# A change to a kernel

A Trainium2 kernel in raw Bass. Each change is traced through the code before it is run; then its result is given, and at the end why.

## The inputs

From the reference program:

~~~python
kernel_name = 'mk_dlrm_tower_d1_rec_r8_a4b44a'
~~~

The reference program's inputs, by name, type and shape:

~~~text
dense_ctx: float32 [512, 16]
ids: int32 [512, 32]
tbl_0: float32 [1000, 16]
tbl_1: float32 [12500, 16]
tbl_2: float32 [1250, 16]
tbl_3: float32 [12500, 16]
tbl_4: float32 [12500, 16]
tbl_5: float32 [1000, 16]
tbl_6: float32 [1250, 16]
tbl_7: float32 [1000, 16]
tbl_8: float32 [125000, 16]
tbl_9: float32 [125000, 16]
tbl_10: float32 [12500, 16]
tbl_11: float32 [12500, 16]
tbl_12: float32 [125000, 16]
tbl_13: float32 [1250, 16]
tbl_14: float32 [1250, 16]
tbl_15: float32 [12500, 16]
tbl_16: float32 [125000, 16]
tbl_17: float32 [1250, 16]
tbl_18: float32 [12500, 16]
tbl_19: float32 [12500, 16]
tbl_20: float32 [1250, 16]
tbl_21: float32 [1250, 16]
tbl_22: float32 [1000, 16]
tbl_23: float32 [1000, 16]
tbl_24: float32 [1250, 16]
tbl_25: float32 [12500, 16]
tbl_26: float32 [1000, 16]
tbl_27: float32 [1250, 16]
tbl_28: float32 [125000, 16]
tbl_29: float32 [1000, 16]
tbl_30: float32 [1000, 16]
tbl_31: float32 [12500, 16]
W_top1: float32 [272, 512]
b_top1: float32 [512]
W_top2: float32 [512, 256]
b_top2: float32 [256]
W_top3: float32 [256, 1]
L0_rec_W0: float32 [128, 1024]
L0_rec_b0: float32 [128]
L0_rec_W1: float32 [128, 2048]
L0_rec_b1: float32 [128]
L0_rec_W2: float32 [128, 2048]
L0_rec_b2: float32 [128]
~~~

## The kernel

This version passes the check below.

~~~python
from contextlib import ExitStack
import concourse.bass as bass
from concourse import mybir
F32 = mybir.dt.float32
F32R = mybir.dt.float32r
I32 = mybir.dt.int32
ALU = mybir.AluOpType
ACT = mybir.ActivationFunctionType
AX_X = mybir.AxisListType.X
P = 128
FIELDS = 32
EMB = 16
HALF = 64
COLS = 512
SAMPLES = COLS // EMB
QUARTER = P // FIELDS
LOOKUPS = SAMPLES // QUARTER
PAIR_TILES = FIELDS // 2 // QUARTER
ROWS = FIELDS + FIELDS // 2
REST = 3 * FIELDS
CROSS_TILES = FIELDS * HALF // P
UNIT = 2
UNITS = CROSS_TILES // UNIT
UNITS0 = PAIR_TILES // UNIT
KINDS = "PSPSPSPP"
SPLIT_UNITS = [k for k in range(UNITS) if KINDS[k] != "P"]
PLAIN_UNITS = [k for k in range(UNITS) if KINDS[k] == "P"]
SPLITS = len(SPLIT_UNITS)
PLAINS = len(PLAIN_UNITS)
PLAIN_RING = 4
WHOLE_RING = 3
PSUM_RING = 2
SPLIT_RING = 5
LAG = 2
LOW_LAG = 3
XREP_PARTS = 2
def kind_of(layer, c, k, chunks):
    if layer == 2 and c == chunks - 1 and KINDS[k] == "D":
        return "S"
    return KINDS[k]
def cin_tower(nc, ids, table, w0a, w0b, w0_rest, w1, w2, biases, dense,
              top1, top1_bias, top2, top2_bias, top3, out):
    chunks = ids.shape[1] // LOOKUPS - 1
    batch = chunks * SAMPLES
    hidden1 = top1.shape[1]
    hidden2 = top2.shape[2]
    tiles1 = hidden1 // P
    tiles2 = hidden2 // P
    assert chunks >= 4 and batch <= COLS
    assert tiles1 == 2 * PSUM_RING and tiles2 <= 2
    x0_dram = nc.dram_tensor("x0_rows", (chunks, ROWS, COLS), F32, kind="Internal").ap()
    plain_no, split_no, whole_no, psum_no = {}, {}, {}, {}
    def number_layer0(c):
        for k in range(UNITS0):
            plain_no[0, c, k] = len(plain_no)
    def number_cross(layer, c):
        for k in range(UNITS):
            kind = kind_of(layer, c, k, chunks)
            if kind == "P":
                plain_no[layer, c, k] = len(plain_no)
            else:
                split_no[layer, c, k] = len(split_no)
                numbers = whole_no if kind == "S" else psum_no
                numbers[layer, c, k] = len(numbers)
    number_layer0(0)
    for c in range(chunks):
        number_cross(1, c)
        if c + 1 < chunks:
            number_layer0(c + 1)
        number_cross(2, c)
    plains_to = {(2, c): plain_no[2, c, PLAIN_UNITS[-1]] + 1 for c in range(chunks)}
    splits_to = {(i, c): split_no[i, c, SPLIT_UNITS[-1]] + 1 for i in (1, 2) for c in range(chunks)}
    with ExitStack() as ctx:
        def sb(name, shape, dt=F32):
            return ctx.enter_context(nc.sbuf_tensor(name, shape, dt))
        def ps(name, cols):
            return ctx.enter_context(nc.psum_tensor(name, [P, cols], F32))
        def sem(name):
            return ctx.enter_context(nc.semaphore(name))
        idx_local = sb("idx_local", [P, (chunks + 1) * LOOKUPS], I32)
        idx = sb("idx", [P, chunks, LOOKUPS], I32)
        gathered = sb("gathered", [P, 2, LOOKUPS * EMB])
        rot = sb("rot", [P, PAIR_TILES + 1, COLS])
        rest_rot = sb("rest_rot", [FIELDS, 2, COLS])
        xrep = sb("xrep", [P, 2, CROSS_TILES, COLS])
        z_plain = sb("z_plain", [P, PLAIN_RING, UNIT, COLS])
        z_whole = sb("z_whole", [P, WHOLE_RING, UNIT, COLS])
        z_high = sb("z_high", [P, SPLIT_RING, UNIT, COLS], F32R)
        z_low = sb("z_low", [P, SPLIT_RING, UNIT, COLS], F32R)
        rest_whole = sb("rest_whole", [FIELDS, COLS])
        rest_parts = sb("rest_parts", [REST, COLS], F32R)
        kept01 = sb("kept01", [P, 2, COLS])
        kept2 = sb("kept2", [P, COLS])
        w0_sb = sb("w0_sb", [P, PAIR_TILES, P])
        w0b_sb = sb("w0b_sb", [P, PAIR_TILES, P])
        w_plain = [None] + [sb(f"w{i}_plain", [P, PLAINS, UNIT, P]) for i in (1, 2)]
        w_low = [None] + [sb(f"w{i}_low", [P, SPLITS, UNIT, P], F32R) for i in (1, 2)]
        w_high = [None] + [sb(f"w{i}_high", [P, SPLITS, UNIT, P], F32R) for i in (1, 2)]
        w_rest = sb("w_rest", [REST, P])
        w_rest_parts = sb("w_rest_parts", [REST, P], F32R)
        bias_sb = sb("bias_sb", [P, 3])
        sums01 = sb("sums01", [P, batch])
        sums2 = sb("sums2", [P, batch])
        top1_bias_sb = sb("top1_bias_sb", [P, tiles1])
        top2_bias_sb = sb("top2_bias_sb", [P, tiles2])
        top3_sb = sb("top3_sb", [P, tiles2])
        out_sb = sb("out_sb", [1, batch])
        dense_sb = sb("dense_sb", [EMB, batch])
        top1d_sb = sb("top1d_sb", [EMB, hidden1])
        staging = z_whole[:].rearrange("p r u n -> p (r u n)")[:, 0:2 * SPLITS * UNIT * P]
        staging = staging.rearrange("p (l j t n) -> p l j t n", l=2, j=SPLITS, t=UNIT)
        w_whole = [None, staging[:, 0], staging[:, 1]]
        spare = xrep[:, 0, :, :].rearrange("p j n -> p (j n)")
        top1_sb = spare[:, 0:2 * hidden1].rearrange("p (t n) -> p t n", t=2)
        top2_sb = spare[:, 2 * hidden1:2 * hidden1 + tiles1 * hidden2].rearrange("p (t n) -> p t n", t=tiles1)
        hid1 = z_plain[:].rearrange("p r u n -> p (r u) n")[:, 0:tiles1, 0:batch]
        hid2 = z_plain[:].rearrange("p r u n -> p (r u) n")[:, tiles1:tiles1 + tiles2, 0:batch]
        y = [ps("y0", COLS), ps("y1", COLS)]
        h = [ps("h0", COLS), ps("h1", COLS)]
        z_psum = ps("z_psum", PSUM_RING * UNIT * COLS)[:].rearrange("p (r u n) -> p r u n", r=PSUM_RING, u=UNIT)
        mlp = [z_psum[:, t // UNIT, t % UNIT, :] for t in range(tiles1)]
        def y_of(layer, c):
            if layer == 0:
                group = 3 * c - 1 if c else 0
            elif layer == 1:
                group = 3 * c + 1
            else:
                group = 3 * c + 3 if c + 1 < chunks else 3 * c + 2
            return y[group % 2]
        ids_loaded = sem("ids_loaded")
        w0_loaded = sem("w0_loaded")
        w_loaded = [None, sem("w1_loaded"), sem("w2_loaded")]
        bias_loaded = sem("bias_loaded")
        dense_loaded = sem("dense_loaded")
        top_loaded = sem("top_loaded")
        idx_ready = sem("idx_ready")
        rows_gathered = [sem("rows_gathered_a"), sem("rows_gathered_b")]
        x0_stored = [sem("x0_stored_a"), sem("x0_stored_b")]
        rest_loaded = sem("rest_loaded")
        rot_loaded = [sem(f"rot_loaded{k}") for k in range(UNITS0)]
        xrep_loaded = [[sem(f"xrep_loaded_{'ab'[u]}{q}") for q in range(XREP_PARTS)] for u in range(2)]
        w0_folded = sem("w0_folded")
        w_high_ready = sem("w_high_ready")
        w_low_ready = sem("w_low_ready")
        plain_made = sem("plain_made")
        plain_used = sem("plain_used")
        split_made = sem("split_made")
        high_made = sem("high_made")
        low_made_pool = sem("low_made_pool")
        low_made_dve = sem("low_made_dve")
        split_used = sem("split_used")
        rest_made = sem("rest_made")
        rest_high = sem("rest_high")
        rest_low = sem("rest_low")
        rest_used = sem("rest_used")
        h_ready = [sem("h0_ready"), sem("h1_ready")]
        kept_ready = [sem("kept0_ready"), sem("kept1_ready"), sem("kept2_ready")]
        kept01_summed = sem("kept01_summed")
        kept2_summed = sem("kept2_summed")
        hid1_acc = sem("hid1_acc")
        hid1_ready = sem("hid1_ready")
        hid2_acc = sem("hid2_acc")
        hid2_ready = sem("hid2_ready")
        score_acc = sem("score_acc")
        score_ready = sem("score_ready")
        out_stored = sem("out_stored")
        block = ctx.enter_context(nc.Block())
        @block.sync
        def _(sp):
            sp.dma_start(idx_local[:], ids).then_inc(ids_loaded, 16)
            sp.dma_start(w0_sb[:], w0a).then_inc(w0_loaded, 16)
            sp.dma_start(w0b_sb[:], w0b).then_inc(w0_loaded, 16)
            for part in range(3):
                sp.dma_start(w_rest[FIELDS * part:FIELDS * (part + 1), :], w0_rest).then_inc(w0_loaded, 16)
            sp.dma_start(bias_sb[:], biases).then_inc(bias_loaded, 16)
            for layer, w in ((1, w1), (2, w2)):
                sp.dma_start(w_whole[layer], w[:, PLAINS:UNITS]).then_inc(w_loaded[layer], 16)
                sp.dma_start(w_plain[layer][:], w[:, 0:PLAINS]).then_inc(w_loaded[layer], 16)
            sp.dma_start(dense_sb[:], dense).then_inc(dense_loaded, 16)
            sp.dma_start(top1d_sb[:], top1[2 * P:2 * P + EMB, :]).then_inc(dense_loaded, 16)
            def store_x0(c):
                u = c % 2
                sp.wait_ge(rows_gathered[u], 16 * LOOKUPS * (c // 2 + 1))
                rows = x0_dram[c].rearrange("f (s n) -> (f s) n", s=QUARTER)
                sp.dma_start(rows[0:P, :], gathered[:, u, :]).then_inc(x0_stored[u], 16)
                sp.dma_start(rows[P:ROWS * QUARTER, :], gathered[0:P // 2, u, :]).then_inc(x0_stored[u], 16)
            def load_rot(c):
                sp.wait_ge(x0_stored[c % 2], 32 * (c // 2 + 1))
                if c:
                    sp.wait_ge(rest_made, c)
                    sp.wait_ge(plain_made, plain_no[0, c - 1, UNITS0 - 1] + 1)
                at = x0_dram[c]
                def window(first_row, *dims):
                    return bass.AP(tensor=at.tensor, offset=at[first_row:first_row + 1, :].offset,
                                   ap=[[COLS * step, count] for step, count in dims] + [[1, COLS]])
                sp.dma_start(rest_rot[:], window(0, (1, FIELDS), (FIELDS // 2, 2))).then_inc(rest_loaded, 16)
                sp.dma_start(rot[:, 0, :], window(0, (1, FIELDS), (0, QUARTER))).then_inc(rot_loaded[0], 16)
                for k in range(UNITS0):
                    sp.dma_start(rot[:, 1 + UNIT * k:1 + UNIT * (k + 1), :],
                                 window(UNIT * k, (1, FIELDS), (PAIR_TILES, QUARTER), (1, UNIT))
                                 ).then_inc(rot_loaded[k], 16)
            def load_xrep(c):
                u = c % 2
                if c >= 2:
                    sp.wait_ge(plain_made, plains_to[2, c - 2])
                    sp.wait_ge(split_made, splits_to[2, c - 2])
                per = CROSS_TILES // XREP_PARTS
                for q in range(XREP_PARTS):
                    for half in range(2):
                        win = x0_dram[c][2 * per * q + half:2 * per * q + half + 1, :]
                        src = bass.AP(tensor=win.tensor, offset=win.offset,
                                      ap=[[0, HALF], [2 * COLS, per], [1, COLS]])
                        sp.dma_start(xrep[HALF * half:HALF * (half + 1), u, per * q:per * (q + 1), :],
                                     src).then_inc(xrep_loaded[u][q], 16)
            for c in range(chunks):
                store_x0(c)
                load_rot(c)
                load_xrep(c)
            sp.dma_start(top1_bias_sb[:], top1_bias).then_inc(top_loaded, 16)
            sp.dma_start(top2_bias_sb[:], top2_bias).then_inc(top_loaded, 16)
            sp.dma_start(top3_sb[:], top3).then_inc(top_loaded, 16)
            sp.wait_ge(plain_made, plains_to[2, chunks - 2])
            sp.wait_ge(split_made, splits_to[2, chunks - 2])
            sp.dma_start(top1_sb, top1[0:2 * P, :].rearrange("(t p) n -> p t n", t=2)).then_inc(top_loaded, 16)
            sp.dma_start(top2_sb, top2).then_inc(top_loaded, 16)
            sp.wait_ge(score_ready, 1)
            sp.dma_start(out, out_sb[:]).then_inc(out_stored, 16)
            sp.wait_ge(out_stored, 16)
        @block.gpsimd
        def _(pool):
            def gather(c, q):
                u = c % 2
                if q == 0 and c >= 2:
                    pool.wait_ge(x0_stored[u], 32 * (c // 2))
                nc.gpsimd.indirect_dma_start(
                    out=gathered[:, u, q * EMB:(q + 1) * EMB], out_offset=None, in_=table,
                    in_offset=bass.IndirectOffsetOnAxis(ap=idx[:, c, q:q + 1], axis=0),
                ).then_inc(rows_gathered[u], 16)
            def make_rest_low(c):
                pool.wait_ge(rest_high, 3 * c + 1)
                nc.gpsimd.tensor_tensor(out=rest_parts[0:FIELDS, :], in0=rest_whole[:],
                                        in1=rest_parts[0:FIELDS, :].bitcast(F32),
                                        op=ALU.subtract).then_inc(rest_low, 1)
            def make_lows(layer, c):
                for k in SPLIT_UNITS:
                    if kind_of(layer, c, k, chunks) == "S":
                        no = split_no[layer, c, k]
                        pool.wait_ge(high_made, no + 1)
                        nc.gpsimd.tensor_tensor(out=z_low[:, no % SPLIT_RING, :, :],
                                                in0=z_whole[:, whole_no[layer, c, k] % WHOLE_RING, :, :],
                                                in1=z_high[:, no % SPLIT_RING, :, :].bitcast(F32),
                                                op=ALU.subtract).then_inc(low_made_pool, 1)
            pool.wait_ge(ids_loaded, 16)
            starts = idx_local[:, chunks * LOOKUPS:(chunks + 1) * LOOKUPS]
            nc.gpsimd.tensor_tensor(out=idx[:],
                                    in0=idx_local[:, 0:chunks * LOOKUPS].rearrange("p (c q) -> p c q", c=chunks),
                                    in1=starts.unsqueeze(1).to_broadcast([P, chunks, LOOKUPS]),
                                    op=ALU.add).then_inc(idx_ready, 1)
            pool.wait_ge(idx_ready, 1)
            for c in range(2):
                for q in range(LOOKUPS):
                    gather(c, q)
            make_rest_low(0)
            for c in range(chunks):
                make_lows(1, c)
                if c + 1 < chunks:
                    make_rest_low(c + 1)
                if c + 2 < chunks:
                    for q in range(LOOKUPS):
                        gather(c + 2, q)
                make_lows(2, c)
        @block.vector
        def _(dve):
            def make_rest(c):
                dve.wait_ge(rest_loaded, 16 * (c + 1))
                if c:
                    dve.wait_ge(rest_low, c)
                    dve.wait_ge(rest_high, 3 * c)
                nc.vector.tensor_tensor(out=rest_whole[:], in0=rest_rot[:, 1, :],
                                        in1=rest_rot[:, 0, :], op=ALU.mult).then_inc(rest_made, 1)
            def make_layer0(c):
                for k in range(UNITS0):
                    no = plain_no[0, c, k]
                    dve.wait_ge(rot_loaded[k], (32 if k == 0 else 16) * (c + 1))
                    if no >= PLAIN_RING:
                        dve.wait_ge(plain_used, no - PLAIN_RING + 1)
                    nc.vector.tensor_tensor(
                        out=z_plain[:, no % PLAIN_RING, :, :],
                        in0=rot[:, 1 + UNIT * k:1 + UNIT * (k + 1), :],
                        in1=rot[:, 0:1, :].to_broadcast([P, UNIT, COLS]),
                        op=ALU.mult).then_inc(plain_made, 1)
            def multiply(layer, c, k, to):
                return nc.vector.tensor_tensor(
                    out=to, in0=xrep[:, c % 2, UNIT * k:UNIT * (k + 1), :],
                    in1=h[layer - 1][:].unsqueeze(1).to_broadcast([P, UNIT, COLS]), op=ALU.mult)
            def make_unit(layer, c, k):
                kind = kind_of(layer, c, k, chunks)
                if kind == "P":
                    no = plain_no[layer, c, k]
                    if no >= PLAIN_RING:
                        dve.wait_ge(plain_used, no - PLAIN_RING + 1)
                    multiply(layer, c, k, z_plain[:, no % PLAIN_RING, :, :]).then_inc(plain_made, 1)
                elif kind == "S":
                    at = whole_no[layer, c, k]
                    if at >= WHOLE_RING:
                        dve.wait_ge(low_made_pool, at - WHOLE_RING + 1)
                    multiply(layer, c, k, z_whole[:, at % WHOLE_RING, :, :]).then_inc(split_made, 1)
                else:
                    at = psum_no[layer, c, k]
                    if at >= PSUM_RING:
                        dve.wait_ge(low_made_dve, at - PSUM_RING + 1)
                    multiply(layer, c, k, z_psum[:, at % PSUM_RING, :, :]).then_inc(split_made, 1)
            def make_low(layer, c, k):
                no = split_no[layer, c, k]
                dve.wait_ge(high_made, no + 1)
                nc.vector.tensor_tensor(out=z_low[:, no % SPLIT_RING, :, :],
                                        in0=z_psum[:, psum_no[layer, c, k] % PSUM_RING, :, :],
                                        in1=z_high[:, no % SPLIT_RING, :, :].bitcast(F32),
                                        op=ALU.subtract).then_inc(low_made_dve, 1)
            def make_layer(layer, c):
                dve.wait_ge(h_ready[layer - 1], 2 * (c + 1))
                for k in range(UNITS):
                    if layer == 1 and k % (UNITS // XREP_PARTS) == 0:
                        dve.wait_ge(xrep_loaded[c % 2][k // (UNITS // XREP_PARTS)], 32 * (c // 2 + 1))
                    make_unit(layer, c, k)
                    if k >= LAG and kind_of(layer, c, k - LAG, chunks) == "D":
                        make_low(layer, c, k - LAG)
                for k in range(UNITS - LAG, UNITS):
                    if kind_of(layer, c, k, chunks) == "D":
                        make_low(layer, c, k)
            def sum_kept01(c):
                dve.wait_ge(kept_ready[0], c + 1)
                dve.wait_ge(kept_ready[1], c + 1)
                nc.vector.tensor_reduce(out=sums01[:, c * SAMPLES:(c + 1) * SAMPLES],
                                        in_=kept01[:, c % 2, :].rearrange("p (s e) -> p s e", e=EMB),
                                        axis=AX_X, op=ALU.add).then_inc(kept01_summed, 1)
            def sum_kept2(c):
                dve.wait_ge(kept_ready[2], c + 1)
                nc.vector.tensor_reduce(out=sums2[:, c * SAMPLES:(c + 1) * SAMPLES],
                                        in_=kept2[:].rearrange("p (s e) -> p s e", e=EMB),
                                        axis=AX_X, op=ALU.add).then_inc(kept2_summed, 1)
            dve.wait_ge(w0_loaded, 16 * 5)
            nc.vector.tensor_tensor(out=w0_sb[:], in0=w0_sb[:], in1=w0b_sb[:], op=ALU.add).then_inc(w0_folded, 1)
            dve.wait_ge(w_high_ready, 1)
            nc.vector.tensor_tensor(out=w_rest_parts[2 * FIELDS:REST, :], in0=w_rest[2 * FIELDS:REST, :],
                                    in1=w_rest_parts[2 * FIELDS:REST, :].bitcast(F32),
                                    op=ALU.subtract).then_inc(w_low_ready, 1)
            for layer in (1, 2):
                for j in range(SPLITS):
                    dve.wait_ge(w_high_ready, 1 + (layer - 1) * SPLITS + j + 1)
                    nc.vector.tensor_tensor(out=w_low[layer][:, j, :, :],
                                            in0=w_whole[layer][:, j, :, :],
                                            in1=w_high[layer][:, j, :, :].bitcast(F32),
                                            op=ALU.subtract).then_inc(w_low_ready, 1)
            make_rest(0)
            make_layer0(0)
            for c in range(chunks):
                make_layer(1, c)
                if c + 1 < chunks:
                    make_rest(c + 1)
                    make_layer0(c + 1)
                if c:
                    sum_kept01(c - 1)
                    sum_kept2(c - 1)
                make_layer(2, c)
            sum_kept01(chunks - 1)
            sum_kept2(chunks - 1)
            dve.wait_ge(score_acc, 1)
            nc.vector.tensor_copy(out_sb[:], y[0][0:1, 0:batch]).then_inc(score_ready, 1)
        @block.tensor
        def _(pe):
            def layer0(c):
                acc = y_of(0, c)
                if c >= 2:
                    pe.wait_ge(kept_ready[2], c - 1)
                for k in range(UNITS0):
                    no = plain_no[0, c, k]
                    pe.wait_ge(plain_made, no + 1)
                    for t in range(UNIT):
                        last = nc.tensor.matmul(acc[:], w0_sb[:, UNIT * k + t, :],
                                                z_plain[:, no % PLAIN_RING, t, :],
                                                start=k + t == 0, stop=False)
                    last.then_inc(plain_used, 1)
                pe.wait_ge(rest_low, c + 1)
                pe.wait_ge(rest_high, 3 * (c + 1))
                nc.tensor.matmul(acc[:], w_rest_parts[:], rest_parts[:],
                                 start=False, stop=True).then_inc(rest_used, 1)
            def high_products(layer, c, k):
                no = split_no[layer, c, k]
                j = SPLIT_UNITS.index(k)
                pe.wait_ge(high_made, no + 1)
                for t in range(UNIT):
                    nc.tensor.matmul(y_of(layer, c)[:], w_high[layer][:, j, t, :],
                                     z_high[:, no % SPLIT_RING, t, :], start=False, stop=False)
                    nc.tensor.matmul(y_of(layer, c)[:], w_low[layer][:, j, t, :],
                                     z_high[:, no % SPLIT_RING, t, :], start=False, stop=False)
            def low_products(layer, c, k, end=False):
                no = split_no[layer, c, k]
                j = SPLIT_UNITS.index(k)
                if kind_of(layer, c, k, chunks) == "S":
                    pe.wait_ge(low_made_pool, whole_no[layer, c, k] + 1)
                else:
                    pe.wait_ge(low_made_dve, psum_no[layer, c, k] + 1)
                for t in range(UNIT):
                    last = nc.tensor.matmul(y_of(layer, c)[:], w_high[layer][:, j, t, :],
                                            z_low[:, no % SPLIT_RING, t, :], start=False,
                                            stop=end and t == UNIT - 1)
                last.then_inc(split_used, 1)
            def plain_products(layer, c, k):
                no = plain_no[layer, c, k]
                j = PLAIN_UNITS.index(k)
                pe.wait_ge(plain_made, no + 1)
                for t in range(UNIT):
                    last = nc.tensor.matmul(y_of(layer, c)[:], w_plain[layer][:, j, t, :],
                                            z_plain[:, no % PLAIN_RING, t, :], start=k + t == 0, stop=False)
                last.then_inc(plain_used, 1)
            def cross(layer, c):
                if layer == 1:
                    pe.wait_ge(h_ready[0], 2 * (c + 1))
                    pe.wait_ge(kept_ready[0], c + 1)
                elif c < chunks - 1:
                    pe.wait_ge(h_ready[1], 2 * (c + 1))
                    pe.wait_ge(kept_ready[1], c + 1)
                else:
                    pe.wait_ge(kept_ready[2], c)
                due = []
                for k in range(UNITS):
                    if KINDS[k] == "P":
                        plain_products(layer, c, k)
                    else:
                        high_products(layer, c, k)
                        due.append(k)
                    while due and (k - due[0] >= LOW_LAG or k == UNITS - 1):
                        low_products(layer, c, due[0], end=k == UNITS - 1 and len(due) == 1)
                        due.pop(0)
            def top_dense():
                pe.wait_ge(dense_loaded, 32)
                for t in range(tiles1):
                    nc.tensor.matmul(mlp[t][:, 0:batch], top1d_sb[:, P * t:P * (t + 1)], dense_sb[:],
                                     start=True, stop=False)
            def top_first(cols, summed):
                pe.wait_ge(top_loaded, 16 * 5)
                pe.wait_ge(kept01_summed, summed)
                for t in range(tiles1):
                    nc.tensor.matmul(mlp[t][:, cols], top1_sb[:, 0, P * t:P * (t + 1)], sums01[:, cols],
                                     start=False, stop=False)
            pe.wait_ge(w0_folded, 1)
            pe.wait_ge(w_low_ready, 1)
            layer0(0)
            pe.wait_ge(w_low_ready, 1 + 2 * SPLITS)
            for c in range(chunks):
                cross(1, c)
                if c + 1 < chunks:
                    layer0(c + 1)
                else:
                    top_dense()
                    top_first(slice(0, batch - SAMPLES), c)
                cross(2, c)
            top_first(slice(batch - SAMPLES, batch), chunks)
            pe.wait_ge(kept2_summed, chunks)
            for t in range(tiles1):
                nc.tensor.matmul(mlp[t][:, 0:batch], top1_sb[:, 1, P * t:P * (t + 1)], sums2[:],
                                 start=False, stop=True).then_inc(hid1_acc, 1)
            for t in range(tiles2):
                for k in range(tiles1):
                    pe.wait_ge(hid1_ready, k + 1)
                    last = nc.tensor.matmul(h[t][:, 0:batch], top2_sb[:, k, P * t:P * (t + 1)], hid1[:, k, :],
                                            start=k == 0, stop=k == tiles1 - 1)
                last.then_inc(hid2_acc, 1)
            for k in range(tiles2):
                pe.wait_ge(hid2_ready, k + 1)
                last = nc.tensor.matmul(y[0][0:1, 0:batch], top3_sb[:, k:k + 1], hid2[:, k, :],
                                        start=k == 0, stop=k == tiles2 - 1)
            last.then_inc(score_acc, 1)
        @block.scalar
        def _(act):
            def relu(dst, src, bias):
                return nc.scalar.activation(dst, src, ACT.Relu, bias=bias)
            def round_high(dst, src):
                return nc.scalar.activation(dst, src, ACT.Copy)
            def make_high(layer, c, k):
                no = split_no[layer, c, k]
                act.wait_ge(split_made, no + 1)
                if no >= SPLIT_RING:
                    act.wait_ge(split_used, no - SPLIT_RING + 1)
                if kind_of(layer, c, k, chunks) == "S":
                    whole = z_whole[:, whole_no[layer, c, k] % WHOLE_RING, :, :]
                else:
                    whole = z_psum[:, psum_no[layer, c, k] % PSUM_RING, :, :]
                round_high(z_high[:, no % SPLIT_RING, :, :], whole).then_inc(high_made, 1)
            def make_rest_high(c, parts):
                if 0 in parts:
                    act.wait_ge(rest_made, c + 1)
                    if c:
                        act.wait_ge(rest_used, c)
                for part in parts:
                    round_high(rest_parts[FIELDS * part:FIELDS * (part + 1), :],
                               rest_whole[:]).then_inc(rest_high, 1)
            def evacuate(layer, c):
                acc = y_of(layer, c)
                if layer == 0:
                    act.wait_ge(rest_used, c + 1)
                else:
                    act.wait_ge(split_used, splits_to[1, c])
                up = slice(HALF, P)
                bias = bias_sb[up, layer:layer + 1]
                relu(h[layer][up, :], acc[up, :], bias).then_inc(h_ready[layer], 1)
                relu(h[layer][0:HALF, :], acc[up, :], bias).then_inc(h_ready[layer], 1)
                if layer == 0 and c >= 2:
                    act.wait_ge(kept01_summed, c - 1)
                relu(kept01[HALF * layer:HALF * (layer + 1), c % 2, :], acc[0:HALF, :],
                     bias_sb[0:HALF, layer:layer + 1]).then_inc(kept_ready[layer], 1)
            def evacuate2(c):
                act.wait_ge(split_used, splits_to[2, c])
                if c:
                    act.wait_ge(kept2_summed, c)
                relu(kept2[:], y_of(2, c)[:], bias_sb[:, 2:3]).then_inc(kept_ready[2], 1)
            act.wait_ge(w0_loaded, 16 * 5)
            round_high(w_rest_parts[:], w_rest[:]).then_inc(w_high_ready, 1)
            for layer in (1, 2):
                act.wait_ge(w_loaded[layer], 32)
                for j in range(SPLITS):
                    round_high(w_high[layer][:, j, :, :],
                               w_whole[layer][:, j, :, :]).then_inc(w_high_ready, 1)
            act.wait_ge(bias_loaded, 16)
            make_rest_high(0, (0, 1, 2))
            evacuate(0, 0)
            for c in range(chunks):
                for j, k in enumerate(SPLIT_UNITS):
                    make_high(1, c, k)
                    if j == 1 and c:
                        evacuate2(c - 1)
                if c + 1 < chunks:
                    make_rest_high(c + 1, (0, 1, 2))
                evacuate(1, c)
                for j, k in enumerate(SPLIT_UNITS):
                    make_high(2, c, k)
                    if j == 1 and c + 1 < chunks:
                        evacuate(0, c + 1)
            evacuate2(chunks - 1)
            act.wait_ge(top_loaded, 16 * 5)
            for t in range(tiles1):
                act.wait_ge(hid1_acc, t + 1)
                relu(hid1[:, t, :], mlp[t][:, 0:batch], top1_bias_sb[:, t:t + 1]).then_inc(hid1_ready, 1)
            for t in range(tiles2):
                act.wait_ge(hid2_acc, t + 1)
                relu(hid2[:, t, :], h[t][:, 0:batch], top2_bias_sb[:, t:t + 1]).then_inc(hid2_ready, 1)
_INS = ["ids", "table", "w0a", "w0b", "w0_rest", "w1", "w2", "biases", "dense",
        "top1", "top1_bias", "top2", "top2_bias", "top3"]
def _laid_out(inputs):
    import numpy as np
    f = {k: np.asarray(v) for k, v in inputs.items()}
    a = {}
    tables = [f[f"tbl_{i}"] for i in range(FIELDS)]
    starts = np.cumsum([0] + [t.shape[0] for t in tables[:-1]])
    batch = f["ids"].shape[0]
    chunks = batch // SAMPLES
    rows = f["ids"].T.reshape(FIELDS, chunks, QUARTER, LOOKUPS).transpose(0, 2, 1, 3).reshape(P, -1)
    offsets = np.repeat(starts.astype(rows.dtype), QUARTER * LOOKUPS).reshape(P, LOOKUPS)
    a["ids"] = np.concatenate([rows, offsets], axis=1)
    a["table"] = np.concatenate(tables, axis=0)
    w0 = f["L0_rec_W0"].reshape(P, FIELDS, FIELDS)
    g, k, t = np.meshgrid(np.arange(FIELDS), np.arange(QUARTER), np.arange(PAIR_TILES), indexing="ij")
    other = (g + PAIR_TILES * k + t) % FIELDS
    a["w0a"] = w0[:, g, other].reshape(P, P, PAIR_TILES).transpose(1, 2, 0)
    w0b = w0[:, other, g]
    w0b[:, :, 0, 0] = 0
    a["w0b"] = w0b.reshape(P, P, PAIR_TILES).transpose(1, 2, 0)
    g = np.arange(FIELDS)
    a["w0_rest"] = w0[:, g, (g + FIELDS // 2) % FIELDS].T
    for i in (1, 2):
        w = f[f"L0_rec_W{i}"].reshape(P, UNITS, UNIT, P).transpose(3, 1, 2, 0)
        a[f"w{i}"] = w[:, PLAIN_UNITS + SPLIT_UNITS]
    a["biases"] = np.stack([f[f"L0_rec_b{i}"] for i in range(3)], axis=1)
    a["dense"] = f["dense_ctx"].T
    a["top1"] = f["W_top1"]
    a["top1_bias"] = f["b_top1"].reshape(-1, P).T
    a["top2"] = f["W_top2"].reshape(-1, P, f["W_top2"].shape[1]).transpose(1, 0, 2)
    a["top2_bias"] = f["b_top2"].reshape(-1, P).T
    a["top3"] = f["W_top3"].reshape(-1, P).T
    return {k: np.ascontiguousarray(v) for k, v in a.items()}
def kernel(**inputs):
    import numpy as np
    import concourse.bacc as bacc
    from concourse.bass_utils import run_bass_kernel_spmd
    laid = _laid_out(inputs)
    batch = np.asarray(inputs["ids"]).shape[0]
    nc = bacc.Bacc("TRN2", target_bir_lowering=False, num_devices=1)
    args = [nc.dram_tensor(name, laid[name].shape, mybir.dt.from_np(laid[name].dtype),
                           kind="ExternalInput").ap() for name in _INS]
    out = nc.dram_tensor("score", (1, batch), F32, kind="ExternalOutput").ap()
    cin_tower(nc, *args, out)
    r = run_bass_kernel_spmd(nc, [{name: laid[name] for name in _INS}], core_ids=[0])
    return r.results[0]["score"].reshape(batch, 1)
~~~

## The check

Each version is built for the chip and then run in the instruction-level simulator with its race detector on. The run must end, and the outputs must be finite and agree with the reference within bounds. A version can fail by a data race, a semaphore race, a deadlock, NaN or inf, wrong values, a read of memory that it has not written, or a refusal by the build. The simulator fills memory that was never written with NaN and refuses most reads of bytes that still belong to an earlier tile.

## Change 1, to the kernel above

~~~diff
--- before.py
+++ after.py
@@ -89,6 +89,14 @@
         z_low = sb("z_low", [P, SPLIT_RING, UNIT, COLS], F32R)
         rest_whole = sb("rest_whole", [FIELDS, COLS])
         rest_parts = sb("rest_parts", [REST, COLS], F32R)
+        x_first = sb("x_first", [FIELDS, COLS])
+        x_parts = sb("x_parts", [2 * FIELDS, COLS], F32R)
+        steps = sb("steps", [2 * FIELDS, (PAIR_TILES + 1) * P], I32)
+        pick_one = sb("pick_one", [2 * FIELDS, FIELDS])
+        pick_rest = sb("pick_rest", [2 * FIELDS, FIELDS], F32R)
+        pick_pairs = sb("pick_pairs", [2 * FIELDS, PAIR_TILES + 1, P], F32R)
+        pick_field = z_high[0:2 * FIELDS, SPLIT_RING - 2:SPLIT_RING, :, :].rearrange(
+            "p r u n -> p (r u n)").rearrange("p (f n) -> p f n", f=FIELDS)
         kept01 = sb("kept01", [P, 2, COLS])
         kept2 = sb("kept2", [P, COLS])
         w0_sb = sb("w0_sb", [P, PAIR_TILES, P])
@@ -119,6 +127,14 @@
         h = [ps("h0", COLS), ps("h1", COLS)]
         z_psum = ps("z_psum", PSUM_RING * UNIT * COLS)[:].rearrange("p (r u n) -> p r u n", r=PSUM_RING, u=UNIT)
         mlp = [z_psum[:, t // UNIT, t % UNIT, :] for t in range(tiles1)]
+        def stores_to(c):
+            return (c + 1) // 2
+        COPIED_BY_DVE = (1, 2)
+        copied_no = {}
+        for k in range(UNITS):
+            copied_no[k] = sum(1 for j in range(k) if (j in COPIED_BY_DVE) == (k in COPIED_BY_DVE)) + 1
+        def copied(k):
+            return (xrep_copied_dve if k in COPIED_BY_DVE else xrep_copied_act), copied_no[k]
         def y_of(layer, c):
             if layer == 0:
                 group = 3 * c - 1 if c else 0
@@ -136,6 +152,17 @@
         idx_ready = sem("idx_ready")
         rows_gathered = [sem("rows_gathered_a"), sem("rows_gathered_b")]
         x0_stored = [sem("x0_stored_a"), sem("x0_stored_b")]
+        steps_ready = sem("steps_ready")
+        rests_ready = sem("rests_ready")
+        picks_ready = sem("picks_ready")
+        first_loaded = sem("first_loaded")
+        first_high = sem("first_high")
+        first_low = sem("first_low")
+        first_spread = sem("first_spread")
+        first_copied = sem("first_copied")
+        xrep_spread = sem("xrep_spread")
+        xrep_copied_act = sem("xrep_copied_act")
+        xrep_copied_dve = sem("xrep_copied_dve")
         rest_loaded = sem("rest_loaded")
         rot_loaded = [sem(f"rot_loaded{k}") for k in range(UNITS0)]
         xrep_loaded = [[sem(f"xrep_loaded_{'ab'[u]}{q}") for q in range(XREP_PARTS)] for u in range(2)]
@@ -184,11 +211,15 @@
                 rows = x0_dram[c].rearrange("f (s n) -> (f s) n", s=QUARTER)
                 sp.dma_start(rows[0:P, :], gathered[:, u, :]).then_inc(x0_stored[u], 16)
                 sp.dma_start(rows[P:ROWS * QUARTER, :], gathered[0:P // 2, u, :]).then_inc(x0_stored[u], 16)
+            def load_first():
+                sp.wait_ge(rows_gathered[0], 16 * LOOKUPS)
+                for s in range(QUARTER):
+                    sp.dma_start(x_first[:, LOOKUPS * EMB * s:LOOKUPS * EMB * (s + 1)],
+                                 gathered[s::QUARTER, 0, :]).then_inc(first_loaded, 16)
             def load_rot(c):
-                sp.wait_ge(x0_stored[c % 2], 32 * (c // 2 + 1))
-                if c:
-                    sp.wait_ge(rest_made, c)
-                    sp.wait_ge(plain_made, plain_no[0, c - 1, UNITS0 - 1] + 1)
+                sp.wait_ge(x0_stored[c % 2], 32 * stores_to(c))
+                sp.wait_ge(rest_made, c)
+                sp.wait_ge(plain_made, plain_no[0, c - 1, UNITS0 - 1] + 1)
                 at = x0_dram[c]
                 def window(first_row, *dims):
                     return bass.AP(tensor=at.tensor, offset=at[first_row:first_row + 1, :].offset,
@@ -212,7 +243,8 @@
                                       ap=[[0, HALF], [2 * COLS, per], [1, COLS]])
                         sp.dma_start(xrep[HALF * half:HALF * (half + 1), u, per * q:per * (q + 1), :],
                                      src).then_inc(xrep_loaded[u][q], 16)
-            for c in range(chunks):
+            load_first()
+            for c in range(1, chunks):
                 store_x0(c)
                 load_rot(c)
                 load_xrep(c)
@@ -230,8 +262,10 @@
         def _(pool):
             def gather(c, q):
                 u = c % 2
-                if q == 0 and c >= 2:
-                    pool.wait_ge(x0_stored[u], 32 * (c // 2))
+                if q == 0 and c == 2:
+                    pool.wait_ge(first_loaded, 16 * QUARTER)
+                elif q == 0 and c > 2:
+                    pool.wait_ge(x0_stored[u], 32 * stores_to(c - 2))
                 nc.gpsimd.indirect_dma_start(
                     out=gathered[:, u, q * EMB:(q + 1) * EMB], out_offset=None, in_=table,
                     in_offset=bass.IndirectOffsetOnAxis(ap=idx[:, c, q:q + 1], axis=0),
@@ -250,6 +284,11 @@
                                                 in0=z_whole[:, whole_no[layer, c, k] % WHOLE_RING, :, :],
                                                 in1=z_high[:, no % SPLIT_RING, :, :].bitcast(F32),
                                                 op=ALU.subtract).then_inc(low_made_pool, 1)
+            nc.gpsimd.iota(steps[:, 0:PAIR_TILES * P].rearrange("p (t g k) -> p t g k", t=PAIR_TILES, k=QUARTER),
+                           [[1, PAIR_TILES], [1, FIELDS], [PAIR_TILES, QUARTER]], base=2 * FIELDS,
+                           channel_multiplier=-1).then_inc(steps_ready, 1)
+            nc.gpsimd.iota(steps[:, PAIR_TILES * P:PAIR_TILES * P + FIELDS], [[1, FIELDS]], base=2 * FIELDS,
+                           channel_multiplier=-1).then_inc(steps_ready, 1)
             pool.wait_ge(ids_loaded, 16)
             starts = idx_local[:, chunks * LOOKUPS:(chunks + 1) * LOOKUPS]
             nc.gpsimd.tensor_tensor(out=idx[:],
@@ -260,7 +299,6 @@
             for c in range(2):
                 for q in range(LOOKUPS):
                     gather(c, q)
-            make_rest_low(0)
             for c in range(chunks):
                 make_lows(1, c)
                 if c + 1 < chunks:
@@ -271,17 +309,60 @@
                 make_lows(2, c)
         @block.vector
         def _(dve):
+            def make_picks():
+                used = steps[:, 0:PAIR_TILES * P + FIELDS]
+                dve.wait_ge(steps_ready, 2)
+                nc.vector.tensor_scalar(used, used, FIELDS - 1, None, ALU.bitwise_and).then_inc(rests_ready, 1)
+                dve.wait_ge(rests_ready, 1)
+                nc.vector.tensor_scalar(pick_one[:], steps[:, PAIR_TILES * P:PAIR_TILES * P + FIELDS], 0, None,
+                                        ALU.is_equal).then_inc(picks_ready, 1)
+                nc.vector.tensor_scalar(pick_pairs[:, 1:PAIR_TILES + 1, :],
+                                        steps[:, 0:PAIR_TILES * P].rearrange("p (t n) -> p t n", t=PAIR_TILES), 0,
+                                        None, ALU.is_equal).then_inc(picks_ready, 1)
+                dve.wait_ge(picks_ready, 1)
+                nc.vector.tensor_copy(pick_pairs[:, 0, :].rearrange("p (g k) -> p g k", k=QUARTER),
+                                      pick_one[:].unsqueeze(2).to_broadcast([2 * FIELDS, FIELDS, QUARTER])
+                                      ).then_inc(picks_ready, 1)
+                nc.vector.tensor_copy(pick_field,
+                                      pick_one[:].unsqueeze(2).to_broadcast([2 * FIELDS, FIELDS, HALF])
+                                      ).then_inc(picks_ready, 1)
+                half = FIELDS // 2
+                nc.vector.tensor_copy(pick_rest[:, 0:half], pick_one[:, half:FIELDS]).then_inc(picks_ready, 1)
+                nc.vector.tensor_copy(pick_rest[:, half:FIELDS], pick_one[:, 0:half]).then_inc(picks_ready, 1)
+            def make_first():
+                dve.wait_ge(first_high, 1)
+                nc.vector.tensor_tensor(out=x_parts[FIELDS:2 * FIELDS, :], in0=x_first[:],
+                                        in1=x_parts[0:FIELDS, :].bitcast(F32),
+                                        op=ALU.subtract).then_inc(first_low, 1)
+                dve.wait_ge(first_copied, 1)
+                for k in range(UNITS0):
+                    dve.wait_ge(first_spread, 2 + k)
+                    nc.vector.tensor_tensor(
+                        out=z_plain[:, plain_no[0, 0, k] % PLAIN_RING, :, :], in0=z_psum[:, k, :, :],
+                        in1=rot[:, 0:1, :].to_broadcast([P, UNIT, COLS]),
+                        op=ALU.mult).then_inc(plain_made, 1)
+                dve.wait_ge(first_spread, 2 + UNITS0)
+                nc.vector.tensor_tensor(out=rest_whole[:], in0=x_first[:], in1=h[1][0:FIELDS, :],
+                                        op=ALU.mult).then_inc(rest_made, 1)
+            def copy_xrep(k):
+                dve.wait_ge(xrep_spread, k + 1)
+                nc.vector.tensor_copy(xrep[:, 0, UNIT * k:UNIT * (k + 1), :],
+                                      z_psum[:, k % PSUM_RING, :, :]).then_inc(xrep_copied_dve, 1)
+            def make_first_rest_low():
+                dve.wait_ge(rest_high, 1)
+                nc.vector.tensor_tensor(out=rest_parts[0:FIELDS, :], in0=rest_whole[:],
+                                        in1=rest_parts[0:FIELDS, :].bitcast(F32),
+                                        op=ALU.subtract).then_inc(rest_low, 1)
             def make_rest(c):
-                dve.wait_ge(rest_loaded, 16 * (c + 1))
-                if c:
-                    dve.wait_ge(rest_low, c)
-                    dve.wait_ge(rest_high, 3 * c)
+                dve.wait_ge(rest_loaded, 16 * c)
+                dve.wait_ge(rest_low, c)
+                dve.wait_ge(rest_high, 3 * c)
                 nc.vector.tensor_tensor(out=rest_whole[:], in0=rest_rot[:, 1, :],
                                         in1=rest_rot[:, 0, :], op=ALU.mult).then_inc(rest_made, 1)
             def make_layer0(c):
                 for k in range(UNITS0):
                     no = plain_no[0, c, k]
-                    dve.wait_ge(rot_loaded[k], (32 if k == 0 else 16) * (c + 1))
+                    dve.wait_ge(rot_loaded[k], (32 if k == 0 else 16) * c)
                     if no >= PLAIN_RING:
                         dve.wait_ge(plain_used, no - PLAIN_RING + 1)
                     nc.vector.tensor_tensor(
@@ -320,8 +401,10 @@
             def make_layer(layer, c):
                 dve.wait_ge(h_ready[layer - 1], 2 * (c + 1))
                 for k in range(UNITS):
-                    if layer == 1 and k % (UNITS // XREP_PARTS) == 0:
-                        dve.wait_ge(xrep_loaded[c % 2][k // (UNITS // XREP_PARTS)], 32 * (c // 2 + 1))
+                    if layer == 1 and c == 0:
+                        dve.wait_ge(*copied(k))
+                    elif layer == 1 and k % (UNITS // XREP_PARTS) == 0:
+                        dve.wait_ge(xrep_loaded[c % 2][k // (UNITS // XREP_PARTS)], 32 * stores_to(c))
                     make_unit(layer, c, k)
                     if k >= LAG and kind_of(layer, c, k - LAG, chunks) == "D":
                         make_low(layer, c, k - LAG)
@@ -339,6 +422,7 @@
                 nc.vector.tensor_reduce(out=sums2[:, c * SAMPLES:(c + 1) * SAMPLES],
                                         in_=kept2[:].rearrange("p (s e) -> p s e", e=EMB),
                                         axis=AX_X, op=ALU.add).then_inc(kept2_summed, 1)
+            make_picks()
             dve.wait_ge(w0_loaded, 16 * 5)
             nc.vector.tensor_tensor(out=w0_sb[:], in0=w0_sb[:], in1=w0b_sb[:], op=ALU.add).then_inc(w0_folded, 1)
             dve.wait_ge(w_high_ready, 1)
@@ -352,8 +436,10 @@
                                             in0=w_whole[layer][:, j, :, :],
                                             in1=w_high[layer][:, j, :, :].bitcast(F32),
                                             op=ALU.subtract).then_inc(w_low_ready, 1)
-            make_rest(0)
-            make_layer0(0)
+            make_first()
+            copy_xrep(COPIED_BY_DVE[0])
+            make_first_rest_low()
+            copy_xrep(COPIED_BY_DVE[1])
             for c in range(chunks):
                 make_layer(1, c)
                 if c + 1 < chunks:
@@ -369,6 +455,30 @@
             nc.vector.tensor_copy(out_sb[:], y[0][0:1, 0:batch]).then_inc(score_ready, 1)
         @block.tensor
         def _(pe):
+            def spread_pairs():
+                pe.wait_ge(picks_ready, 6)
+                pe.wait_ge(first_high, 1)
+                pe.wait_ge(first_low, 1)
+                nc.tensor.matmul(y[1][:], pick_pairs[:, 0, :], x_parts[:],
+                                 start=True, stop=True).then_inc(first_spread, 1)
+                for k in range(UNITS0):
+                    for t in range(UNIT):
+                        last = nc.tensor.matmul(z_psum[:, k, t, :], pick_pairs[:, 1 + UNIT * k + t, :], x_parts[:],
+                                                start=True, stop=True)
+                    last.then_inc(first_spread, 1)
+                nc.tensor.matmul(h[1][0:FIELDS, :], pick_rest[:], x_parts[:],
+                                 start=True, stop=True).then_inc(first_spread, 1)
+            def spread_xrep(k):
+                if k < PSUM_RING:
+                    pe.wait_ge(plain_made, k + 1)
+                else:
+                    pe.wait_ge(*copied(k - PSUM_RING))
+                for t in range(UNIT):
+                    fields = slice(2 * (UNIT * k + t), 2 * (UNIT * k + t) + 2)
+                    last = nc.tensor.matmul(z_psum[:, k % PSUM_RING, t, :],
+                                            pick_field[:, fields, :].rearrange("p f n -> p (f n)"),
+                                            x_parts[:], start=True, stop=True)
+                last.then_inc(xrep_spread, 1)
             def layer0(c):
                 acc = y_of(0, c)
                 if c >= 2:
@@ -381,6 +491,8 @@
                                                 z_plain[:, no % PLAIN_RING, t, :],
                                                 start=k + t == 0, stop=False)
                     last.then_inc(plain_used, 1)
+                    if c == 0:
+                        spread_xrep(k)
                 pe.wait_ge(rest_low, c + 1)
                 pe.wait_ge(rest_high, 3 * (c + 1))
                 nc.tensor.matmul(acc[:], w_rest_parts[:], rest_parts[:],
@@ -446,7 +558,10 @@
                                      start=False, stop=False)
             pe.wait_ge(w0_folded, 1)
             pe.wait_ge(w_low_ready, 1)
+            spread_pairs()
             layer0(0)
+            for k in range(UNITS0, UNITS):
+                spread_xrep(k)
             pe.wait_ge(w_low_ready, 1 + 2 * SPLITS)
             for c in range(chunks):
                 cross(1, c)
@@ -488,6 +603,10 @@
                 else:
                     whole = z_psum[:, psum_no[layer, c, k] % PSUM_RING, :, :]
                 round_high(z_high[:, no % SPLIT_RING, :, :], whole).then_inc(high_made, 1)
+            def copy_xrep(k):
+                act.wait_ge(xrep_spread, k + 1)
+                round_high(xrep[:, 0, UNIT * k:UNIT * (k + 1), :],
+                           z_psum[:, k % PSUM_RING, :, :]).then_inc(xrep_copied_act, 1)
             def make_rest_high(c, parts):
                 if 0 in parts:
                     act.wait_ge(rest_made, c + 1)
@@ -523,10 +642,19 @@
                     round_high(w_high[layer][:, j, :, :],
                                w_whole[layer][:, j, :, :]).then_inc(w_high_ready, 1)
             act.wait_ge(bias_loaded, 16)
+            act.wait_ge(first_loaded, 16 * QUARTER)
+            round_high(x_parts[0:FIELDS, :], x_first[:]).then_inc(first_high, 1)
+            act.wait_ge(first_spread, 1)
+            round_high(rot[:, 0, :], y[1][:]).then_inc(first_copied, 1)
+            copy_xrep(0)
             make_rest_high(0, (0, 1, 2))
             evacuate(0, 0)
+            copies = [k for k in range(1, UNITS) if k not in COPIED_BY_DVE]
             for c in range(chunks):
                 for j, k in enumerate(SPLIT_UNITS):
+                    if c == 0:
+                        for at in copies[2 * j:2 * j + 2]:
+                            copy_xrep(at)
                     make_high(1, c, k)
                     if j == 1 and c:
                         evacuate2(c - 1)
~~~

### Trace

1. The hunks in order.
- SBUF: adds `x_first`, `x_parts`, `steps`, `pick_one`, `pick_rest`, `pick_pairs`, and `pick_field`, an alias of `z_high` slots 3 and 4 on partitions 0-63.
- Helpers: `stores_to`, `copied`, eleven semaphores.
- SP: `load_first` replaces store, rot and xrep loads for chunk 0; the loop starts at 1.
- Pool: the gather reuse waits change, two iotas are added, `make_rest_low(0)` leaves.
- DVE: adds `make_picks`, `make_first`, `copy_xrep`, `make_first_rest_low`; changes the counts in `make_rest`, `make_layer0`, `make_layer`.
- PE: adds `spread_pairs` and `spread_xrep`, using `y[1]`, all four `z_psum` banks and `h[1]`.
- ACT: rounds `x_first`, copies `y[1]` to `rot[:, 0]`, copies xrep units 0, 3-7.

2. Space. At the largest batch, 512, with `hidden1` = 512, in bytes per partition: xrep 65536, z_plain 16384, z_whole 12288, z_high and z_low 40960, rot 10240, rest_rot 4096, rest_whole and rest_parts 4096, kept 6144, w0 pair 4096, w_plain 10240, w_low and w_high 12288, w_rest pair 1024, gathered 1024, sums 4096, out 2048, dense 2048, top1d 2048, idx pair 1056, small vectors about 50. That is about 199,760. New: 2048+2048+2560+128+128+2560 = 9472. The total is about 209,230 against about 208 KiB. It fits, with smaller batches easier. PSUM gains no tensor.

3. Data loaded by `load_first`. Partition p of `gathered` is field*4+s, from the `transpose(0, 2, 1, 3)`. `gathered[s::QUARTER, 0, :]` takes 32 partitions, 128 columns, through dim 0, into `x_first[:, 128s:128s+128]`. This is row f of x0. Four DMAs give 64, the value waited for by ACT and by `gather(2, 0)`. DVE reads `x_first` only after `first_high`, which follows ACT's wait.

4. Store counts. `stores_to(1)=1` (set b, first store), `stores_to(2)=1` (set a, first), `stores_to(3)=2`, `stores_to(4)=2`. These match stores actually made per set. `rows_gathered` still counts chunk 0, so `c // 2 + 1` in `store_x0` is right: c=2 needs 256. Can gather increments of chunk 2 meet the 128 wait? No: they wait for `first_loaded` 64, issued after it. gather(3) waits for set b at 32, gather(4) for set a at 32; both name the right reader. `rest_loaded` 16c and `rot_loaded[0]` 32c fit loads starting at c=1, and `xrep_loaded[0]` at c=2 needs 32, made by two halves.

5. Pick matrices. The iota gives 64 + t + g + 4k - p, always positive for p<64; `bitwise_and` 31 then `is_equal` 0 selects p%32 == (g+4k+t)%32, which is `other` in `_laid_out`, with column g*4+k. `pick_one` selects p%32 == f. `pick_rest` swaps halves, giving (g+16)%32. `pick_field` columns f*64+n; `fields` = 2j, 2j+1 gives 128 columns, halves 0 and 1, the same as `load_xrep`. Both 32-row blocks select, so high + low is summed. Each output is one high plus one low, close to the original fp32 value.

6. Order inside `make_picks`. The in-place AND is followed by a wait on `rests_ready`; copies of `pick_one` follow `picks_ready` 1, raised by the first tensor_scalar. Could the second increment meet that wait? VectorE is strict FIFO and the `pick_one` instruction comes first. Six increments are issued, and PE waits for 6. Steps are complete at `steps_ready` 2.

7. Operand rules. The two-input DVE additions start both inputs at partition 0. `x_parts[32:64]` is only an output. DVE instructions have at most one PSUM input (`z_psum` with `rot`, `h[1]` with `x_first`). PE writes at most 512 fp32 per bank, K=64, F32R on both sides. Pool touches only SBUF.

8. First spreads. `first_spread`: 1 = y[1], 2 and 3 = z_psum units 0 and 1, 4 = h[1]. DVE waits 2, 3, then 4. ACT waits 1 before `y[1]`. `layer0(0)` accumulates in y[0] (group 0), another bank. cross(1,0) reuses y[1] (group 1) after `kept_ready[0]`, which ACT raises later than its copy. `h[1]` is next written in evacuate(1,0), on ACT after `rest_made` 1 in `make_rest_high(0)`. `rot[:, 0]` is read after `first_copied`; load_rot(1) overwrites it after `plain_made` 2.

9. xrep ring. copied numbers: k=0 ACT 1; k=1, 2 DVE 1, 2; k=3..7 ACT 2..6. spread 0, 1 wait for `plain_made` 1, 2, when DVE has finished those banks. spread 2 waits ACT 1, 3 DVE 1, 4 DVE 2, 5 ACT 2, 6 ACT 3, 7 ACT 4. Each guards exactly the two banks reused. ACT does 0, then 3,4 / 5,6 / 7, matching the numbering.

10. Deadlock trace. PE: plain 0, spread 0, plain 1, spread 1, wait rest_low 1. DVE: make_first, copy 1 (spread count 2, available before PE's rest wait), rest_low after rest_high 1. ACT: copy 0, then the three rest highs. PE does the rest product and spread 2; DVE copies 2. ACT evacuates (0,0), copies 3 and 4, then needs split_made 1: DVE needs only h_ready[0] and copied 0, 1. Copies 5, 6 need spreads 5, 6, which need ACT 2, 3, already made. make_high for k=3 needs copied(3). Copy 7 needs ACT 4, made. make_high for k=5 needs copied 4 and 5. DVE's k=7 plain is no=6, needing plain_used 3, from cross(1,0), after spread 7. No cycle.

11. Alias of z_high. Does ACT overwrite slots 3, 4 before PE is done? Splits 0-2 use slots 0-2. Split 3 belongs to layer 2, after evacuate(1,0) waited for `split_used` 3, incremented by PE after all spreads; PE matmuls complete in program order. Closed.

12. `rest_low` now has two incrementers. Pool's increment for c=1 waits rest_high 4, hence rest_made 2, hence DVE's make_rest(1), which waited for rest_low 1. The values are therefore ordered. `z_psum` is reused by `top_dense` after high_made values that follow ACT's copy 7; DVE's copies precede the units PE has consumed.

13. xrep slot 0. DVE multiplies wait for `copied(k)` in layer 1; layer 2 follows. load_xrep(2) waits for layer 2's plain and split counts, so its DMA follows all reads and, through them, the copies. x0_dram[0] is neither written nor read now.

14. Weighing: no fault stands. The riskiest new access is `pick_field` sharing `z_high` slots 3-4, closed by `act.wait_ge(split_used, splits_to[1, c])`; next is the interleaved copy ring, closed by `pe.wait_ge(*copied(k - PSUM_RING))`. The forecast is a pass, the residue being build limits on strided DMA slices or iota.

Verdict before the run: it passes the check (chance of passing: 87 in 100).

### Result

The version passed the check. It also gave the right result on a Trainium2 chip.

## Why change 1 passed

A near version failed with a data race:

~~~text
RaceCondition: Single-core race (core 0)
WRITE(rot) without proper synchronization with prior op READ(rot) which is DVE instruction #18, but this WRITE is only synchronized with DVE instructions through #0. The current op is SDMA packets on HWDGE queue of SP (qSPDynamicHW) engines 0,1,2,3,4,5,6,7,8,9,10,11,12,13,14,15 (#20 on engine 0).
Prior Instruction I-977 : DVE TensorTensor wait:S[first_spread]>=3 out=[dt.float32@z_plain_set+1024:[[4096, 128], [1, 1024]]] in=[dt.float32@z_psum_set+1024:[[2048, 128], [1, 1024]], dt.float32@rot_set:[[2560, 128], [0, 2], [1, 512]]] op=AluOpType.mult  update:S[plain_made]++1
[cut]
~~~

From that version to this one:

~~~diff
--- before.py
+++ after.py
@@ -219,7 +219,6 @@
             def load_rot(c):
                 sp.wait_ge(x0_stored[c % 2], 32 * stores_to(c))
-                if c > 1:
-                    sp.wait_ge(rest_made, c)
-                    sp.wait_ge(plain_made, plain_no[0, c - 1, UNITS0 - 1] + 1)
+                sp.wait_ge(rest_made, c)
+                sp.wait_ge(plain_made, plain_no[0, c - 1, UNITS0 - 1] + 1)
                 at = x0_dram[c]
                 def window(first_row, *dims):
~~~

The fragile place is the reuse of `rot` by the first `load_rot` that SP runs, `load_rot(1)`. Chunk 0 no longer loads `rot` by DMA. ACT writes `rot[:, 0, :]` from `y[1]`, and DVE reads it twice in `make_first`, raising `plain_made` to 1 and 2. SP then overwrites `rot` in `load_rot(1)`. The store wait there orders the load only behind chunk 1's stores, which say nothing about DVE.

One wait that is enough to keep it right is `sp.wait_ge(plain_made, plain_no[0, c - 1, UNITS0 - 1] + 1)`. At c=1 this is a wait for 2, so both multiplies have finished. They themselves follow ACT's copy through `first_copied`.

The near version put this wait and the `rest_made` wait under `if c > 1:`, so `load_rot(1)` had neither. Its message names the second multiply (`first_spread` >= 3, output `z_plain_set+1024`) as the read of `rot`, and an SP DMA as the unordered write, synchronised with DVE only through #0. The message prints no destination slice; the write is likely the DMA into `rot[:, 0, :]`. The rule comes from the code and the message: a DMA that overwrites a buffer must be ordered behind an engine's last read of it, here by a wait. The kernel before the change had the same waits under `if c:`, which covers c=1.

The trace in hindsight. Step 8 decided the case the near run tests: "load_rot(1) overwrites it after `plain_made` 2", and `plain_no[0, 0, 1] + 1` is indeed 2. Step 14 ranked `pick_field` and the copy ring above it, although the near run, which drops the `rest_made` and `plain_made` waits at c=1 together, shows that `load_rot(1)` cannot drop both. The recount holds for the space total (199,760 + 9472, under about 208 KiB), the six `picks_ready` increments, the ring waits (ACT 1, DVE 1, DVE 2, ACT 2, 3, 4) and `plain_used` 3 for plain unit 6. The result settles step 14's open doubt about strided DMA slices and the iota: both build, and the chip run was right as well.

To carry over. When the first trip of a loop gets its buffer from other engines instead of the usual DMA, check that the first remaining DMA into that buffer still waits for the new path's last reader, with the wait's value worked out for that trip.
